# A change to a kernel

A Trainium2 kernel in raw Bass. Each change is traced through the code before it is run; then its result is given, and at the end why.

## The inputs

From the reference program:

~~~python
kernel_name = 'mk_xattn_ffn_d4_seqx_r8_194e41'
~~~

The reference program's inputs, by name, type and shape:

~~~text
x: float32 [64, 128, 128]
ctx_1024: float32 [64, 120, 128]
fside_BxSxS2_0: float32 [64, 128, 120]
mask_Bx1xSxS2_ik1: int32 [64, 1, 128, 120]
mask_BxSxS2_bk1: bool [64, 128, 120]
L0_xattn_Wq: float32 [128, 128]
L0_xattn_bq: float32 [128]
L0_xattn_Wk: float32 [128, 128]
L0_xattn_bk: float32 [128]
L0_xattn_Wv: float32 [128, 128]
L0_xattn_bv: float32 [128]
L0_xattn_Wo: float32 [128, 128]
L0_xattn_bo: float32 [128]
L0_xattn_distance_scaling: float32 []
L0_ffn_weight: float32 [128, 128]
L1_xattn_W_q: float32 [128, 128]
L1_xattn_b_q: float32 [128]
L1_xattn_W_k: float32 [128, 128]
L1_xattn_b_k: float32 [128]
L1_xattn_W_v: float32 [128, 128]
L1_xattn_b_v: float32 [128]
L1_xattn_W_o: float32 [128, 128]
L1_xattn_b_o: float32 [128]
L1_ffn_w1: float32 [512, 128]
L1_ffn_conv_w: float32 [512, 1, 3]
L1_ffn_conv_b: float32 [512]
L1_ffn_w2: float32 [128, 512]
L2_xattn_Wq: float32 [128, 128]
L2_xattn_Wk: float32 [128, 128]
L2_xattn_Wv: float32 [128, 128]
L2_xattn_Wo: float32 [128, 128]
L2_xattn_bo: float32 [128]
L2_ffn_W1: float32 [8, 128, 512]
L2_ffn_b1: float32 [8, 512]
L2_ffn_W2: float32 [8, 512, 128]
L2_ffn_b2: float32 [8, 128]
L3_xattn_Wq: float32 [128, 128]
L3_xattn_bq: float32 [128]
L3_xattn_Wk: float32 [128, 128]
L3_xattn_bk: float32 [128]
L3_xattn_Wv: float32 [128, 128]
L3_xattn_bv: float32 [128]
L3_ffn_ln1_weight: float32 [128]
L3_ffn_ln1_bias: float32 [128]
L3_ffn_ln2_weight: float32 [128]
L3_ffn_ln2_bias: float32 [128]
L3_ffn_qkv_weight: float32 [256, 128]
L3_ffn_proj_weight: float32 [128, 128]
L3_ffn_router_weight: float32 [128, 8]
L3_ffn_moe_w1: float32 [8, 128, 512]
L3_ffn_moe_w2: float32 [8, 512, 128]
~~~

## The kernel

This version passes the check below. Parts that the changes do not touch are left out, as marked.

~~~python
from contextlib import ExitStack
import numpy as np
import concourse.bass as bass
from concourse import mybir
F32 = mybir.dt.float32
BF16 = mybir.dt.bfloat16
F16 = mybir.dt.float16
I32 = mybir.dt.int32
U8 = mybir.dt.uint8
ALU = mybir.AluOpType
ACT = mybir.ActivationFunctionType
AX = mybir.AxisListType
P = 128
NB = 64
# ... lines 15 to 26 left out
ROUND = 1.5 * 2.0 ** 23
LAST = 4
_ORDER = [0, 10, 1, 11, 2, 12, 3, "ln1", "ln1b", 4, 13, "end"]
GO = {s: k + 1 for k, s in enumerate(_ORDER)}
if LAST < 4:
    GO["end"] = int(2 * LAST) + 2
W_IN = {0: 32, 1: 64, 2: 96, 3: 128, "ln1": 144, 4: 176, "ln2": 192}
G0 = 2 * NE * FC
def build(nc, d, out, last_stage=99):
    with ExitStack() as ctx:
# ... lines 37 to 39 left out
        h_all = sb("h_all", [P, NB, P])
        xT_all = sb("xT_all", [P, NB, P])
# ... lines 42 to 57 left out
        rows = sb("rows", [P, 2, P])
        stats = sb("stats", [P, NB, 6])
        rstd = sb("rstd", [P, NB])
        nmr = sb("nmr", [P, NB])
# ... lines 62 to 94 left out
        wconv = h_all[:, 0:12, :].rearrange("p a n -> p (a n)").rearrange("p (k n) -> p k n", k=3)
        convb = h_all[0:3, 12:14, :].rearrange("p a n -> p (a n)").bitcast(BF16)
        wscale = h_all[:, 16, :]
        w2q = h_all[:, 17:19, :].rearrange("p a n -> p (a n)").bitcast(BF16).rearrange("p (c n) -> p c n", c=FC)
        ternT = h_all[:, 19, 0:P // 2].bitcast(BF16)
        sm = sb("sm", [P, 12])
# ... lines 101 to 105 left out
        ra, rb, rc_, rd = (work[:, k, :].rearrange("p (s e) -> p s e", e=NE) for k in range(4))
        selbf = workb[:, 0, :]
        ps = ctx.enter_context(nc.psum_tensor("ps", [P, 8, 512], F32))
        a_ps = [ps[:, 0, :], ps[:, 1, :]]
        b_ps = [ps[:, 2:4, :].rearrange("p a n -> p (a n)"), ps[:, 4:6, :].rearrange("p a n -> p (a n)")]
        front, back = ps[:, 6, :], ps[:, 7, :]
        mT_ps = ps[:, 0, 0:64].bitcast(BF16)
        oT_ps = ps[:, 1, 0:P]
# ... lines 114 to 125 stand in the diff
        USES.update({n: [0, 1, 2, 3] for n in ("xn_ready", "xbo_ready", "ctx_in0", "ctx_in1")})
        USES.update({n: [0, 1, 3] for n in ("bias_ready", "bias_in0", "bias_in1")})
        USES.update({n: [0] for n in ("bln_ready", "biasf_ready")})
        USES.update({n: [0, 1, 2, 4] for n in ("oT_out", "oT_ready", "wo_ready", "rec_ready")})
        USES.update({n: [4] for n in ("u_in0", "u_in1", "y_out0", "y_out1")})
        USES.update({n: [10, 11, 12, 13] for n in ("f_xn", "f_T", "f_xT")})
        USES.update({n: [10, 11] for n in ("f_mm", "f_q", "f_qT", "f_qTs", "f_out")})
        USES.update({n: [11] for n in ("f_act", "f_nrm", "f_o", "f_scale")})
# ... lines 134 to 137 left out
        def bc(ap, n):
            return ap.unsqueeze(1).to_broadcast([ap.shape[0], n, ap.shape[1]])
# ... lines 140 to 148 left out
        def at(tensor, i):
            if isinstance(i, int):
                return tensor[:, i, :]
            return tensor[:, bass.ds(i, 1), :].rearrange("p a n -> p (a n)")
        def at4(tensor, t):
            return tensor[:, bass.ds(4 * t, 4), :]
        def col(tensor, i):
            return tensor[:, bass.ds(i, 1)]
        def steps(eng, body, n=NB, before=0, after=2):
# ... lines 158 to 162 left out
            with eng.Fori(0, turns) as t:
# ... lines 164 to 172 left out
        def _(sp):
            sp.dma_start(x[:], d["x"].rearrange("b s n -> s b n")).then_inc(S["x_init"], 16)
            sp.dma_start(cpack[:], d["cpack"]).then_inc(S["consts_in"], 16)
            sp.dma_start(xT_all[:, 0:4, :], d["bpack"]).then_inc(S["consts_in"], 16)
            sp.dma_start(xT_all[:, 4:4 + NH, :], d["selpack"]).then_inc(S["consts_in"], 16)
# ... lines 178 to 190 left out
            for e in range(NE):
                sp.dma_start(w2_sb[:, e, :, :],
                             d["L2_W2"][e].rearrange("(c p) n -> p c n", p=P)).then_inc(S["moe_w_in"], 16)
            def att_loads(s, I):
# ... lines 195 to 207 left out
                if s == 4:
                    for c in range(2):
                        sp.dma_start(xn[c * NB:(c + 1) * NB, j, :],
                                     u_dram[:, bass.ds(2 * num(I) + c, 1), :].rearrange("s a n -> s (a n)")
                                     ).then_inc(S[f"u_in{j}"], 16)
            def attention(s):
                if s:
                    sp.wait_ge(S["stage_go"], GO[s])
# ... lines 216 to 222 stand in the diff
                    i = num(I)
                    sp.wait_ge(S["T_ready"], nth("T_ready", s, i))
                    sp.sem_inc(S["sp_step"], 1)
                    if s in (0, 1, 3):
                        sp.wait_ge(S["bias_ready"], nth("bias_ready", s, i))
                    sp.sem_inc(S["sp_step"], 1)
                    att_loads(s, item(I, 2))
                reload((0, 0))
# ... lines 231 to 235 left out
                def store_y(I):
                    sp.wait_ge(S["x_done"], nth("x_done", s, num(I)))
                    sp.sem_inc(S["sp_step"], 1)
                    for c in range(2):
                        sp.dma_start(y_dram[:, bass.ds(2 * num(I) + c, 1), :].rearrange("s a n -> s (a n)"),
                                     y_sb[c * NB:(c + 1) * NB, I[1], :]).then_inc(S[f"y_out{I[1]}"], 16)
                steps(sp, body)
            for s in range(4):
                if s <= LAST:
                    attention(s)
            if LAST >= 4:
                sp.wait_ge(S["ffn2_done"], 1)
                sp.dma_start(w1_sb[:], d["L3_W1"].rearrange("e p f -> p e f")).then_inc(S["moe_w_in"], 16)
                for e in range(NE):
                    sp.dma_start(w2_sb[:, e, :, :],
# ... lines 251 to 263 stand in the diff
        @block.tensor
        def _(pe):
            pe.wait_ge(S["setup_dve"], 1)
            pe.transpose(ps[:, 0, 0:64].bitcast(BF16), workb[:, 0, 0:P], identb[:]).then_inc(S["setup_pe"], 1)
            pe.matmul(ps[:, 1, 0:P], onesf, work[:, 3, 0:P], start=True, stop=True)
            pe.matmul(ps[:, 2, 0:2], onesf, sm[:, 0:2], start=True, stop=True).then_inc(S["setup_pe"], 1)
            def attention(s):
                nk = nkeys(s)
                bias = {0: biasb, 1: biasb, 3: biasb}.get(s)
                def turn(I, first=False, out_read=False):
                    t, j = I
                    i = num(I)
                    if out_read and s != 3:
                        pe.wait_ge(S["x_done"], nth("x_done", s, i - 4))
                    if not first:
                        pe.wait_ge(S["vf_ready"], nth("vf_ready", s, i - 1))
                    if s < 4:
                        pe.wait_ge(S["xn_ready"], nth("xn_ready", s, i))
                        pe.wait_ge(S[f"ctx_in{j}"], nth_dma("ctx_in0", s, t))
                    else:
                        pe.wait_ge(S[f"u_in{j}"], 2 * nth_dma("u_in0", s, t))
                    mm = pe.transpose(front[:, 0:P], xn[:, j, :], ident)
                    if s < 4:
                        mm = pe.transpose(front[:, P:P + NC], ctx_sb[:, j, :], ident[0:NC, 0:NC])
                    mm.then_inc(S["T_ready"], 1)
# ... lines 289 to 302 left out
                def scores_by_query(I, first, groups):
                    t, j = I
                    i = num(I)
                    if 0 in groups:
                        pe.wait_ge(S["q_ready"], nth("q_ready", s, i))
                        pe.wait_ge(S["k_ready"], nth("k_ready", s, i))
                        if bias is not None:
                            pe.wait_ge(S["bias_ready"], nth("bias_ready", s, i))
                    b = biasb[:, j, 0:nk] if bias is not None else causalb[:, (0 if s == 2 else 1), 0:nk]
                    for g in groups:
                        if not (first and g < 2):
                            pe.wait_ge(S["max_ready"], nth("max_ready", s, i, g - 1, NG))
                        pe.matmul(a_ps[g % 2][:, 0:HG * nk], identb[:], bc(b, HG), start=True, stop=False)
# ... lines 316 to 322 left out
                def scores_by_key(I, first, k):
# ... lines 324 to 330 left out
                    if s == 0:
                        pe.matmul(o, biasf[:, j, 0:nk], bc(ident, NG), start=True, stop=False, skip_group_check=True)
                    else:
                        b = biasb[:, j, 0:nk] if bias is not None else causalb[:, (0 if s == 2 else 1), 0:nk]
                        pe.matmul(o, b, bc(identb[:], NG), start=True, stop=False, skip_group_check=True)
# ... lines 336 to 347 left out
                def values(I, first, half):
# ... lines 349 to 355 left out
                    for block in range(8 * half, 8 * half + 8):
                        h = block % NG * HG + block // NG
                        o, q = back[:, h * 27:h * 27 + 27], slice(block * P, (block + 1) * P)
# ... lines 359 to 376 left out
                def body(I, has):
                    now, done, last, nxt, far = I, item(I, -2), item(I, -1), item(I, 1), item(I, 2)
# ... lines 379 to 383 left out
                    if has(-2):
                        turn_out(done)
# ... lines 386 to 391 left out
                    if has(-2):
                        project_out(done)
# ... lines 394 to 399 left out
                    if has(2):
                        turn(far, False, has(-2))
# ... lines 402 to 410 left out
                pe.wait_ge(S["stage_go"], GO[s])
                pe.wait_ge(S["stage_w_in"], W_IN[s])
                turn((0, 0), True)
# ... lines 414 to 416 left out
                turn((0, 1))
# ... lines 418 to 421 left out
            def hadamard_ffn():
                pe.wait_ge(S["stage_go"], GO[10])
                with pe.Fori(0, NB // 4) as t:
# ... lines 425 to 441 left out
            def conv_ffn():
                def turn(I, used):
                    for k in range(2):
                        pair("f_xn", I, k)
                        if used and not k:
                            pair("f_xT", item(I, -1))
                        pe.transpose(ps[:, 6, k * P:(k + 1) * P], xn[:, 2 * I[1] + k, :], ident
                                     ).then_inc(S["f_T"], 1)
# ... lines 450 to 478 left out
                def body(I, has):
# ... lines 480 to 483 left out
                    if has(2):
                        turn(item(I, 2), has(1))
                    if has(0):
                        down(I, has(-1))
                pe.wait_ge(S["stage_go"], GO[11])
                steps(pe, body, NB // 2, 3, 1)
            def turn_all(s):
                with pe.Fori(0, NB // 4) as t:
# ... lines 492 to 495 left out
            def expert_ffn():
                pe.wait_ge(S["stage_go"], GO[12])
                turn_all(12)
                pe.wait_ge(S["f_xT"], nth("f_xT", 12, NB - 1))
                pe.wait_ge(S["moe_w_in"], 16 * NE)
                units = [(e, half) for e in range(NE) for half in range(2)]
                def up(u):
                    e, half = units[u]
                    rhs = xT_all[:, half * 32:half * 32 + 32, e * 16:e * 16 + 16]
# ... lines 505 to 523 left out
                with pe.Fori(0, NB // 4) as t:
# ... lines 525 to 527 left out
            def moe():
                turn_all_moe()
                pe.wait_ge(S["route_dve"], 1)
                pe.matmul(ps[:, 0, :], trib[:], selbf, start=True, stop=True)
                pe.matmul(ps[:, 1, :], onesb[:], selbf, start=True, stop=True).then_inc(S["route_pe"], 1)
                pe.wait_ge(S["route_dve"], 2)
                pe.wait_ge(S["moe_w_in"], 16 * (2 * NE + 1))
                def up(t, e):
                    rhs = at4(xT_all, t).rearrange("p a n -> p (a n)")
                    n = t * (NE * FC) + e * FC
                    for c in range(FC):
                        pe.wait_ge(S["f_gelu"], G0 + n + c + 1 - FC)
                        pe.matmul(ps[:, c, :], w1_sb[:, e, c * P:(c + 1) * P], rhs, start=True, stop=True
                                  ).then_inc(S["f_up"], 1)
                def down(t, e):
                    n = t * NE + e
                    pe.wait_ge(S["f_acc"], G0 // FC + n - 1)
                    pe.wait_ge(S["f_gelu"], G0 + (n + 1) * FC)
                    for r in range(4):
                        for c in range(FC):
                            mm = pe.matmul(ps[:, 4 + e % 2, r * P:(r + 1) * P], hid[:, e % 2, c, r * P:(r + 1) * P],
                                           w2_sb[:, e, c, :], start=c == 0, stop=c == FC - 1)
                    mm.then_inc(S["f_down"], 1)
                with pe.Fori(0, NB // 4) as t:
                    up(t, 0)
                    for e in range(NE):
                        if e + 1 < NE:
                            up(t, e + 1)
                        down(t, e)
            def turn_all_moe():
                with pe.Fori(0, NB // 4) as t:
# ... lines 559 to 562 left out
                    for j in range(4):
                        wait4("f_xT", 13, t, j)
                        pe.matmul(ps[:, 7, bass.ds((4 * t + j) * NE, NE)], work[:, j, 0:P], router[:],
                                  start=True, stop=True).then_inc(S["f_lg"], 1)
# ... lines 567 to 580 left out
            if LAST >= 4:
                attention(4)
                moe()
        @block.scalar
        def _(act):
            def sqrt_stats(n):
                act.wait_ge(S["sq_in"], n)
                act.activation(t1[:], t1[:], ACT.Sqrt).then_inc(S["sq_out"], 1)
            def attention(s):
# ... lines 590 to 595 left out
                def scale_q(I):
                    t, j = I
                    act.wait_ge(S["proj_ready"], nth("proj_ready", s, num(I)))
                    for g in range(NG):
                        ins = act.activation(qgrp[:, j, g, :], front[:, 0:P], ACT.Identity,
                                             bias=qbias[:, s, g:g + 1], scale=qscale[:, s, g:g + 1])
                    ins.then_inc(S["q_ready"], 1)
                def log_dist(I):
                    t, j = I
                    if s == 0:
                        act.wait_ge(S[f"bias_in{j}"], nth_dma("bias_in0", s, t))
                        act.activation(bln[:, j, :], braw[:, j, :], ACT.Ln, bias=sm[:, 11:12]
# ... lines 608 to 623 left out
                def norm_in(I, wait=True):
# ... lines 625 to 629 left out
                    act.activation(xn[:, j, :], at(x, num(I)), ACT.Identity, bias=col(nmr, num(I)),
                                   scale=col(rstd, num(I))).then_inc(S["xn_ready"], 1)
# ... lines 632 to 649 left out
                act.wait_ge(S["stage_go"], GO[s])
# ... lines 651 to 660 left out
            def turned(s, dst, pad=0):
                def f(t):
                    for j in range(4):
                        act.wait_ge(S["f_T"], nth("f_T", s, 4 * t + j))
                        act.copy(dst(t, j), ps[:, j, 0:P]).then_inc(S["f_xT"], 1)
# ... lines 666 to 671 left out
            def hadamard_ffn():
                act.wait_ge(S["stage_go"], GO[10])
                copy = turned(10, lambda t, j: work[:, j, 0:P])
                with act.Fori(0, NB // 4) as t:
                    copy(t)
                    quant_turned(10, t, P)
            def conv_ffn():
                def pair(name, I, k=1):
                    act.wait_ge(S[name], nth(name, 11, 2 * num(I) + k))
                def norm(I, used):
                    for k in range(2):
                        i = 2 * num(I) + k
                        if used:
                            pair("f_xn", item(I, -2), k)
                        act.activation(nrm[:, 2 * I[1] + k, :], at(x, i), ACT.Identity, bias=col(nmr, i),
                                       scale=col(rstd, i)).then_inc(S["f_nrm"], 1)
                def body(I, has):
                    if has(3):
                        norm(item(I, 3), has(1))
# ... lines 691 to 713 left out
                act.wait_ge(S["stage_go"], GO[11])
                steps(act, body, NB // 2, 3, 1)
            def expert_ffn():
                act.wait_ge(S["stage_go"], GO[12])
                copy = turned(12, lambda t, j: at(xT_all, 4 * t + j))
                with act.Fori(0, NB // 4) as t:
                    copy(t)
                for u in range(2 * NE):
                    if u >= 2:
                        act.wait_ge(S["f_down"], u - 1)
                    for c in range(FC):
# ... lines 725 to 730 stand in the diff
                    act.wait_ge(S["f_copied"], 4 * t + 4)
                    copy(t)
                act.wait_ge(S["route_act"], 1)
                act.activation(t2[:], t2[:], ACT.Exp).then_inc(S["route_act"], 1)
                with act.Fori(0, NB // 4) as t:
                    for e in range(NE):
                        n = t * NE + e
                        act.wait_ge(S["f_down"], G0 // FC + n - 1)
                        for c in range(FC):
                            act.wait_ge(S["f_up"], G0 + n * FC + c + 1)
                            act.activation(hid[:, e % 2, c, :], ps[:, c, :], ACT.Gelu).then_inc(S["f_gelu"], 1)
            sqrt_stats(1)
            if LAST >= 0:
                attention(0)
                sqrt_stats(2)
            if LAST >= 0.5:
                hadamard_ffn()
                sqrt_stats(3)
            if LAST >= 1:
                attention(1)
                sqrt_stats(4)
            if LAST >= 1.5:
                conv_ffn()
                sqrt_stats(5)
            if LAST >= 2:
                attention(2)
                sqrt_stats(6)
            if LAST >= 2.5:
                expert_ffn()
                sqrt_stats(7)
            if LAST >= 3:
# ... lines 762 to 768 stand in the diff
        @block.vector
        def _(dve):
            chain = [0]
            def link(ins):
                chain[0] += 1
                ins.then_inc(S["dve_step"], 1)
                dve.wait_ge(S["dve_step"], chain[0])
            class Loop:
                def __init__(self, times, per):
                    self.times, self.per, self.base = times, per, chain[0]
                    chain[0] += times * per
                def turn(self, t):
                    self.t, self.k = t, 0
                def mark(self, ins):
                    self.k += 1
                    ins.then_inc(S["dve_step"], 1)
                def hold(self):
                    dve.wait_ge(S["dve_step"], self.base + self.t * self.per + self.k)
                def end(self):
                    assert self.k == self.per, (self.k, self.per)
            go = [0]
            def let_go(ins):
                go[0] += 1
                ins.then_inc(S["stage_go"], 1)
            def finish_stats(n):
                me, mo, ve, vo = stats[:, :, 1], stats[:, :, 4], stats[:, :, 2], stats[:, :, 5]
                link(dve.tensor_tensor(t1[:], ve, vo, ALU.add))
                link(dve.tensor_tensor(t2[:], me, mo, ALU.subtract))
                link(dve.tensor_tensor(t2[:], t2[:], t2[:], ALU.mult))
                link(dve.tensor_scalar(t1[:], t1[:], 1.0 / P, EPS, ALU.mult, ALU.add))
                link(dve.scalar_tensor_tensor(t1[:], t2[:], 0.25, t1[:], ALU.mult, ALU.add))
                dve.tensor_tensor(t2[:], me, mo, ALU.add).then_inc(S["sq_in"], 1)
                dve.wait_ge(S["sq_in"], n)
                dve.wait_ge(S["sq_out"], n)
                link(dve.reciprocal(rstd[:], t1[:]))
                ins = dve.scalar_tensor_tensor(nmr[:], t2[:], -0.5, rstd[:], ALU.mult, ALU.mult)
                link_go(ins)
            def link_go(ins):
                go[0] += 1
                ins.then_inc(S["stage_go"], 1)
                dve.wait_ge(S["stage_go"], go[0])
            def normalise(dst, i, src=x):
                return dve.tensor_scalar(dst, at(src, i), col(rstd, i), col(nmr, i), ALU.mult, ALU.add)
            def bn(i, src=x):
                o = stats[:, i, :] if isinstance(i, int) else stats[:, bass.ds(i, 1), :].rearrange("p a n -> p (a n)")
                return dve.bn_stats(o, at(src, i))
            def all_stats(src):
                with dve.Fori(0, NB) as t:
                    bn(t, src).then_inc(S["dve_step"], 1)
                chain[0] += NB
                dve.wait_ge(S["dve_step"], chain[0])
            dve.wait_ge(S["consts_in"], 16 * N_CONSTS)
            link(dve.tensor_copy(identb[:], cpack[:, 0:P]))
            dve.tensor_copy(causalb[:], xT_all[:, 0:2, :])
            dve.tensor_copy(trib[:], xT_all[:, 2, :])
            dve.tensor_copy(onesb[:], xT_all[:, 3, :])
            dve.tensor_copy(selb[:], xT_all[:, 4:4 + NH, :])
# ... lines 826 to 829 left out
            dve.memset(sm[:, 11:12], 1e-9)
            for s in range(5):
                dve.tensor_scalar(qscale[:, s, :], groupmask, QSCALE[s], None, ALU.mult)
                dve.tensor_scalar(qbias[:, s, :], groupmask, cols[:, 2 * s:2 * s + 1], QSCALE[s], ALU.mult, ALU.mult)
            link(dve.scalar_tensor_tensor(dscale[:], dscale[:], -1.0, dscale[:], ALU.mult, ALU.min))
            dve.wait_ge(S["weights_in"], 16 * N_WEIGHTS)
            w0, w1, w2 = work[:, 0, 0:P], work[:, 1, :], work[:, 2, :]
            dve.tensor_reduce(sm[:, 0:1], w1, AX.X, ALU.add, apply_absolute_value=True)
            dve.tensor_reduce(sm[:, 1:2], w2, AX.X, ALU.add, apply_absolute_value=True)
            link(dve.tensor_reduce(sm[:, 2:3], w0, AX.X, ALU.add, apply_absolute_value=True))
            link(dve.tensor_scalar(sm[:, 2:3], sm[:, 2:3], 1.0 / P, 1e-5, ALU.mult, ALU.max))
            link(dve.reciprocal(sm[:, 3:4], sm[:, 2:3]))
            dve.tensor_scalar(work[:, 3, 0:P], ident, sm[:, 2:3], None, ALU.mult)
            link(dve.tensor_scalar(work[:, 3, P:2 * P], w0, sm[:, 3:4], 0.5, ALU.mult, ALU.is_gt))
            link(dve.tensor_scalar(work[:, 3, 2 * P:3 * P], w0, sm[:, 3:4], -0.5, ALU.mult, ALU.is_lt))
            dve.tensor_tensor(workb[:, 0, 0:P], work[:, 3, P:2 * P], work[:, 3, 2 * P:3 * P], ALU.subtract
                              ).then_inc(S["setup_dve"], 1)
            dve.wait_ge(S["setup_pe"], 2)
            dve.tensor_copy(ternT, ps[:, 0, 0:64].bitcast(BF16))
            dve.tensor_copy(wscale, ps[:, 1, 0:P])
            link(dve.tensor_scalar(sm[:, 4:6], ps[:, 2, 0:2], 1.0 / (P * FF), 1e-5, ALU.mult, ALU.max))
            link(dve.reciprocal(sm[:, 6:8], sm[:, 4:6]))
            for k, w in ((0, w1), (1, w2)):
                link(dve.tensor_scalar(w, w, sm[:, 6 + k:7 + k], ROUND, ALU.mult, ALU.add))
                link(dve.tensor_scalar(w, w, -ROUND, -1.0, ALU.add, ALU.max))
            link(dve.tensor_scalar(w1, w1, 1.0, sm[:, 4:5], ALU.min, ALU.mult))
            link(dve.tensor_scalar(w2q.rearrange("p c n -> p (c n)"), w2, 1.0, None, ALU.min))
            for k in range(3):
                link(dve.tensor_tensor(wconv[:, k, :], w1, ex[:, 0, k * FF:(k + 1) * FF], ALU.mult))
            bias_left = ex[0:3, 1, 0:FF]
            link(dve.tensor_copy(convb, bias_left))
            for r in range(2):
                link(dve.scalar_tensor_tensor(bias_left, convb, behind[0:3, r:r + 1], bias_left, ALU.mult, ALU.add))
                link(dve.tensor_copy(convb, bias_left))
            dve.wait_ge(S["x_init"], 16)
            all_stats(x)
            finish_stats(1)
            def attention(s):
                nk = nkeys(s)
                def keys(I):
# ... lines 870 to 872 left out
                    dve.scalar_tensor_tensor(
                        kblk[:, j, 0:HG * nk].rearrange("p (a n) -> p a n", a=HG), bc(front[:, P:P + nk], HG),
                        cols[:, 2 * s + 1:2 * s + 2], bl(inmask, nk), ALU.add, ALU.mult
                    ).then_inc(S["k_ready"], 1)
                def values_in(I, used, out=False):
# ... lines 878 to 883 left out
                    dve.tensor_tensor(vf[0:nk, j, :], front[0:nk, 2 * P:3 * P], rows[0:nk, 0, :], ALU.add
# ... lines 885 to 908 left out
                def divide(I):
# ... lines 910 to 913 left out
                    dve.tensor_reduce(pv, back[:, 0:NH * 27].rearrange("p (h a e) -> p h e a", h=NH, a=3),
                                      AX.X, ALU.add).then_inc(S["osum_ready"], 1)
                    dve.wait_ge(S["osum_ready"], nth("osum_ready", s, i))
                    if s == 3:
                        dve.tensor_scalar(rec[:, j, :], pv[:, :, 8], 1e-6, None, ALU.add).then_inc(S["eps_ready"], 1)
# ... lines 919 to 921 left out
                        dve.scalar_tensor_tensor(rec[:, j, :], negmax[:, j, :], -MASKED / 2, rec[:, j, :],
                                                 ALU.is_lt, ALU.mult).then_inc(S["eps_ready"], 1)
# ... lines 924 to 927 left out
                    dve.tensor_tensor(o_sb[:, j, :].rearrange("p (h e) -> p h e", e=DH), pv[:, :, 0:DH],
                                      bl(rec[:, j, :], DH), ALU.mult).then_inc(S["o_ready"], 1)
                def nth_o(i, k):
                    return i * 3 + k
                def add_out(I):
                    t, j = I
                    i = num(I)
                    if s == 3:
                        dve.wait_ge(S["o_ready"], nth("o_ready", s, i))
                        ins = dve.tensor_tensor(at(x, i), o_sb[:, j, :], at(x, i), ALU.add)
                    elif s < 3:
                        dve.wait_ge(S["wo_ready"], nth("wo_ready", s, i))
                        dve.wait_ge(S["xbo_ready"], nth("xbo_ready", s, i))
                        ins = dve.tensor_tensor(at(x, i), front[:, 3 * P:4 * P], at(x, i), ALU.add)
                    else:
                        dve.wait_ge(S["wo_ready"], nth("wo_ready", s, i))
                        ins = dve.tensor_copy(y_sb[:, j, :], front[:, 3 * P:4 * P])
                    ins.then_inc(S["x_done"], 1)
                def new_stats(I):
                    i = num(I)
                    if s < 4:
                        dve.wait_ge(S["x_done"], nth("x_done", s, i))
                        bn(i).then_inc(S["dve_step"], 1)
                def body(I, has):
                    done, last, nxt = item(I, -2), item(I, -1), item(I, 1)
                    if has(-2):
                        divide(done)
# ... lines 955 to 960 left out
                    if has(-2):
                        if s == 4 and has(-4):
                            dve.wait_ge(S[f"y_out{done[1]}"], 2 * nth_dma("y_out0", 4, done[0] - 1))
                        add_out(done)
# ... lines 965 to 968 left out
                    if has(-2):
                        new_stats(done)
# ... lines 971 to 973 left out
                dve.wait_ge(S["stage_w_in"], W_IN[s])
# ... lines 975 to 979 left out
                if s < 4:
                    chain[0] += NB
                    dve.wait_ge(S["dve_step"], chain[0])
            def quantise(n, src, k0, hi, tmp, dst, mark, hold, out, dequant=False):
                for j in range(n):
                    mark(dve.tensor_reduce(sc[:, k0 + j, 0:1], src(j), AX.X, ALU.max, apply_absolute_value=True))
                hold()
                for j in range(n):
                    mark(dve.tensor_scalar(sc[:, k0 + j, 1:2], sc[:, k0 + j, 0:1], 1e-5, 1.0 / hi, ALU.max, ALU.mult))
                hold()
                for j in range(n):
                    mark(dve.reciprocal(sc[:, k0 + j, 2:3], sc[:, k0 + j, 1:2]))
                hold()
                for j in range(n):
                    mark(dve.tensor_scalar(tmp(j), src(j), sc[:, k0 + j, 2:3], ROUND, ALU.mult, ALU.add))
                hold()
                for j in range(n):
                    if dequant:
                        ins = dve.tensor_scalar(dst(j), tmp(j), -ROUND, sc[:, k0 + j, 1:2], ALU.add, ALU.mult)
                    else:
                        ins = dve.tensor_scalar(dst(j), tmp(j), -ROUND, None, ALU.add)
                    ins.then_inc(out, 1)
            def hadamard_ffn():
                L = Loop(NB // 4, 4 * 4 + 4 + 4 + 4)
                with dve.Fori(0, NB // 4) as t:
                    L.turn(t)
                    for j in range(4):
                        normalise(xn[:, j, :], 4 * t + j).then_inc(S["f_xn"], 1)
                    dve.wait_ge(S["f_mm"], nth("f_mm", 10, 4 * t + 3))
                    quantise(4, lambda j: ps[:, j, P:2 * P], 0, 7.0, lambda j: work[:, j, 0:P],
                             lambda j: workb[:, j, 0:P], L.mark, L.hold, S["f_q"])
                    for j in range(4):
                        dve.wait_ge(S["f_out"], nth("f_out", 10, 4 * t + j))
                        L.mark(dve.scalar_tensor_tensor(work[:, j, P:2 * P], ps[:, j, 384:512], sc[:, j, 1:2],
                                                        wscale, ALU.mult, ALU.mult))
                    L.hold()
                    for j in range(4):
                        L.mark(dve.tensor_tensor(at(x, 4 * t + j), work[:, j, P:2 * P], at(x, 4 * t + j), ALU.add))
                    L.hold()
                    for j in range(4):
                        L.mark(bn(4 * t + j))
                    L.end()
                dve.wait_ge(S["dve_step"], chain[0])
            def conv_ffn():
                def pair(name, I, k=1):
                    dve.wait_ge(S[name], nth(name, 11, 2 * num(I) + k))
                def quantised(name, I, **kw):
                    k = [0]
                    def mark(ins):
                        k[0] += 1
                        ins.then_inc(S[name], 1)
                    def hold():
                        dve.wait_ge(S[name], num(I) * 8 + k[0])
                    quantise(2, mark=mark, hold=hold, **kw)
                    assert k[0] == 8
                def quantise_x(I, used):
# ... lines 1036 to 1039 left out
                    quantised("qx_step", I, src=lambda k: nrm[:, j + k, :], k0=4 + j, hi=127.0,
                              tmp=lambda k: nrm[:, j + k, :], dst=lambda k: xn[:, j + k, :],
                              out=S["f_xn"], dequant=True)
                def quantise_hidden(I, used):
# ... lines 1044 to 1047 left out
                    quantised("qh_step", I, src=lambda k: work[:, j + k, :], k0=j, hi=127.0,
                              tmp=lambda k: work[:, j + k, :], dst=lambda k: workb[:, j + k, :],
                              out=S["f_q"])
                    for k in range(2):
                        dve.tensor_scalar(sc[:, j + k, 3:4], sc[:, j + k, 1:2], sm[:, 5:6], None, ALU.mult
                                          ).then_inc(S["f_scale"], 1)
                def add_out(I):
                    j = 2 * I[1]
                    for k in range(2):
# ... lines 1057 to 1059 left out
                        dve.scalar_tensor_tensor(at(x, i), ps[:, 5, k * P:(k + 1) * P], sc[:, j + k, 3:4],
                                                 at(x, i), ALU.mult, ALU.add).then_inc(S["f_o"], 1)
                    for k in range(2):
                        pair("f_o", I, k)
                        bn(2 * num(I) + k).then_inc(S["dve_step"], 1)
# ... lines 1065 to 1072 left out
                chain[0] += NB
                dve.wait_ge(S["dve_step"], chain[0])
            def expert_ffn():
                with dve.Fori(0, NB // 4) as t:
                    for j in range(4):
                        dve.wait_ge(S["f_T"], nth("f_T", 12, 4 * t + j - 4))
                        normalise(xn[:, j, :], 4 * t + j).then_inc(S["f_xn"], 1)
                for u in range(2 * NE):
                    e, half = u // 2, u % 2
                    dve.wait_ge(S["f_down"], u + 1)
                    dve.tensor_scalar(h_all[:, half * 32:half * 32 + 32, e * 16:e * 16 + 16],
                                      ps[:, 4 + u % 2, :].rearrange("p (b n) -> p b n", n=16),
                                      b2c[:, e:e + 1], None, ALU.add).then_inc(S["f_acc"], 1)
                L = Loop(NB // 4, 8)
                with dve.Fori(0, NB // 4) as t:
                    L.turn(t)
                    for j in range(4):
                        dve.wait_ge(S["f_backT"], 4 * t + j + 1)
                        L.mark(dve.tensor_tensor(at(x, 4 * t + j), ps[:, j, 0:P], at(x, 4 * t + j), ALU.add))
                    L.hold()
                    dve.sem_inc(S["f_back"], 4)
                    for j in range(4):
# ... lines 1095 to 1128 stand in the diff
                with dve.Fori(0, NB // 4) as t:
                    L.turn(t)
                    for j in range(4):
                        dve.wait_ge(S["f_T"], nth("f_T", 13, 4 * t + j - 4))
                        L.mark(normalise(xn[:, j, :], 4 * t + j, h_all))
                    L.hold()
                    L.mark(dve.tensor_tensor(xn[:], xn[:], bc(rows[:, 0, :], 4), ALU.mult))
                    L.hold()
                    dve.tensor_tensor(xn[:], xn[:], bc(rows[:, 1, :], 4), ALU.add).then_inc(S["f_xn"], 4)
                    L.end()
                dve.wait_ge(S["f_lg"], NB)
                dve.wait_ge(S["f_cp"], 2 * NB)
                lg = ps[:, 7, :].rearrange("p (s e) -> p s e", e=NE)
                m1, m2, top = t1[:], t2[:], nmr[:]
                def pick(logits, m, sel):
                    link(dve.tensor_reduce(m, logits, AX.X, ALU.max))
                    link(dve.tensor_tensor(sel, logits, bl(m, NE), ALU.is_ge))
                    link(dve.tensor_tensor(sel, sel, bc(descend, NB), ALU.mult))
# ... lines 1147 to 1149 left out
                link(dve.scalar_tensor_tensor(rb, ra, MASKED, lg, ALU.mult, ALU.add))
                pick(rb, m2, rc_)
                link(dve.tensor_tensor(selbf.rearrange("p (s e) -> p s e", e=NE), ra, rc_, ALU.add))
                dve.tensor_tensor(m2, m2, m1, ALU.subtract).then_inc(S["route_dve"], 1)
                dve.wait_ge(S["route_dve"], 1)
                dve.sem_inc(S["route_act"], 1)
                dve.wait_ge(S["route_act"], 2)
                link(dve.tensor_scalar(m1, m2, 1.0, None, ALU.add))
                link(dve.reciprocal(m1, m1))
                link(dve.tensor_tensor(m2, m2, m1, ALU.mult))
                link(dve.tensor_tensor(ra, ra, bl(m1, NE), ALU.mult))
                link(dve.tensor_tensor(rc_, rc_, bl(m2, NE), ALU.mult))
                link(dve.tensor_tensor(coef, ra, rc_, ALU.add))
                dve.wait_ge(S["route_pe"], 1)
                total = ps[:, 1, :].rearrange("p (s e) -> p s e", e=NE)
                link(dve.tensor_copy(ra, total))
                old, new = ra, rb
                k = 1
                while k < NB:
                    link(dve.tensor_tensor(new[:, k:, :], old[:, k:, :], old[:, :NB - k, :], ALU.add))
                    link(dve.tensor_copy(new[:, 0:k, :], old[:, 0:k, :]))
                    old, new = new, old
                    k *= 2
                link(dve.tensor_tensor(new, old, total, ALU.subtract))
# ... lines 1174 to 1179 stand in the diff
                    for e in range(NE):
                        dve.wait_ge(S["f_down"], G0 // FC + t * NE + e + 1)
                        for r in range(4):
                            i = 4 * t + r
                            L.mark(dve.scalar_tensor_tensor(
                                at(x, i), ps[:, 4 + e % 2, r * P:(r + 1) * P],
                                coef[:, bass.ds(i, 1), e:e + 1].rearrange("p a n -> p (a n)"), at(x, i),
                                ALU.mult, ALU.add))
                        L.hold()
                        dve.sem_inc(S["f_acc"], 1)
                    L.end()
                link_go(dve.memset(sm[:, 9:10], 0.0))
# ... lines 1192 to 1212 left out
            if LAST >= 4:
                hidden_in()
                attention(4)
                moe()
        @block.gpsimd
        def _(pool):
            def settled():
                pool.sem_inc(S["pool_step"], 1)
            def attention(s):
                nk = nkeys(s)
                def bias(I, used):
# ... lines 1224 to 1229 left out
                    if s == 0:
                        pool.wait_ge(S["bln_ready"], nth("bln_ready", s, i))
                        settled()
                        pool.tensor_scalar(biasf[:, j, :], bln[:, j, :], dscale[:, 0:1], None, ALU.mult
# ... lines 1234 to 1241 left out
                    pool.tensor_scalar(biasb[:, j, :], raw, 0.0, MASKED, ALU.is_equal, ALU.mult
# ... lines 1243 to 1261 left out
                def add_bo(I):
                    i = num(I)
                    if s < 3:
                        pool.wait_ge(S["xn_ready"], nth("xn_ready", s, i))
                        pool.tensor_tensor(at(x, i), at(x, i), rows[:, 1, :], ALU.add).then_inc(S["xbo_ready"], 1)
                    if s == 3:
                        pool.wait_ge(S["xn_ready"], nth("xn_ready", s, i))
                def body(I, has):
                    if has(1):
                        bias(item(I, 1), has(-1))
# ... lines 1272 to 1274 left out
                pool.wait_ge(S["stage_go"], GO[s])
                pool.wait_ge(S["stage_w_in"], W_IN[s])
                bias((0, 0), False)
                steps(pool, body)
            def expert_back():
                pool.wait_ge(S["f_acc"], 2 * NE)
                with pool.Fori(0, NB // 4) as t:
                    for j in range(4):
# ... lines 1283 to 1288 stand in the diff
                        pool.wait_ge(S["f_xT"], nth("f_xT", 13, 4 * t + j))
                        settled()
                        pool.tensor_copy(at(xT_all, 4 * t + j), work[:, j, 0:P]).then_inc(S["f_cp"], 1)
                    for j in range(4):
                        pool.wait_ge(S["f_cp"], NB + 4 * t + j + 1)
                        pool.wait_ge(S["f_lg"], 4 * t + j + 1)
                        pool.sem_inc(S["f_copied"], 1)
            pool.sem_inc(S["f_back"], 4)
            pool.sem_inc(S["f_copied"], 4)
# ... lines 1298 to 1300 left out
                attention(1)
            if LAST >= 2:
                attention(2)
            if LAST >= 2.5:
                expert_back()
                pool.wait_ge(S["stage_go"], GO[12] + 1)
                pool.sem_inc(S["ffn2_done"], 1)
            if LAST >= 3:
# ... lines 1309 to 1314 stand in the diff
    from concourse.bass_utils import run_bass_kernel_spmd as run
    a = {n: np.ascontiguousarray(v) for n, v in inputs.items()}
    f = np.float32
    eye = np.eye(P, dtype=f)
    had = np.array([[1.0]])
    while had.shape[0] < P:
        had = np.block([[had, had], [had, -had]])
    had = (had / np.sqrt(P)).astype(f)
# ... lines 1323 to 1349 left out
    rows = np.stack([np.stack(v) for v in (
# ... lines 1351 to 1353 left out
    arrays = {
        "x": a["x"], "ctx": a["ctx_1024"], "dist": a["fside_BxSxS2_0"],
        "mask1": a["mask_Bx1xSxS2_ik1"].reshape(NB, P, NC), "mask3": a["mask_BxSxS2_bk1"],
        "cpack": cpack, "bpack": bpack, "selpack": selpack, "wm": wm, "cols": cols, "rows": rows,
# ... lines 1358 to 1373 left out
~~~

## The check

Each version is built for the chip and then run in the instruction-level simulator with its race detector on. The run must end, and the outputs must be finite and agree with the reference within bounds. A version can fail by a data race, a semaphore race, a deadlock, NaN or inf, wrong values, a read of memory that it has not written, or a refusal by the build. The simulator fills memory that was never written with NaN and refuses most reads of bytes that still belong to an earlier tile.

## Change 1, to the kernel above

~~~diff
--- before.py
+++ after.py
@@ -114,12 +114,12 @@
         u_dram = nc.dram_tensor("u_dram", [NB, P, P], F32, kind="Internal").ap()
         y_dram = nc.dram_tensor("y_dram", [NB, P, P], F32, kind="Internal").ap()
         names = """consts_in weights_in stage_w_in u_out ctx_in0 ctx_in1 bias_in0 bias_in1 u_in0 u_in1
-            y_out0 y_out1 y_in moe_w_in out_done stage_go sq_in sq_out dve_step setup_dve setup_pe
+            y_out0 y_out1 y_in0 y_in1 y_in2 y_in3 moe_w_in out_done stage_go sq_in sq_out dve_step setup_dve setup_pe
             xn_ready T_ready xcT_ready proj_ready vproj_ready vf_ready v1_ready vleft_ready v2_ready vparts_ready osum_ready el_ready q_ready k_ready bln_ready
             biasf_ready bias_ready a_ready max_ready mparts_ready mT_out mT_ready b_ready e_ready pv_ready rec_ready eps_ready
             o_ready oT_out oT_ready wo_ready xbo_ready x_done
             f_nrm f_o f_scale qx_step qh_step f_xn f_T f_xT f_mm f_q f_qT f_qTs f_out f_act f_up f_gelu f_down f_acc f_cp f_back f_backT
-            f_lg f_copied u_made y_added x_init pool_step route_dve route_pe route_act ffn2_done sp_step""".split()
+            f_lg f_copied h_ready un_ready u_made y_added x_added x_init pool_step route_dve route_pe route_act ffn2_done sp_step""".split()
         S = {n: ctx.enter_context(nc.semaphore(n)) for n in names}
         ATT = [0, 1, 2, 3, 4]
         USES = {n: ATT for n in names}
@@ -216,7 +216,7 @@
                 sp.dma_start(wm[:], d["wm"][s].rearrange("m p n -> p m n")).then_inc(S["stage_w_in"], 16)
                 sp.dma_start(rows[:], d["rows"][s].unsqueeze(0).to_broadcast([P, 2, P])).then_inc(S["stage_w_in"], 16)
                 if s == 4:
-                    sp.wait_ge(S["u_out"], 16)
+                    sp.wait_ge(S["u_out"], 64)
                 att_loads(s, (0, 0))
                 att_loads(s, (0, 1))
                 def reload(I):
@@ -251,13 +251,17 @@
                                  d["L3_W2"][e].rearrange("(c p) n -> p c n", p=P)).then_inc(S["moe_w_in"], 16)
                 sp.wait_ge(S["stage_go"], GO["ln1"])
                 sp.dma_start(rows[:], d["rows"][5].unsqueeze(0).to_broadcast([P, 2, P])).then_inc(S["stage_w_in"], 16)
-                sp.wait_ge(S["u_made"], 1)
-                sp.dma_start(u_dram.rearrange("s b n -> b s n"), xT_all[:]).then_inc(S["u_out"], 16)
+                for c in range(4):
+                    sp.wait_ge(S["u_made"], NB // 16 * (c + 1))
+                    part = slice(c * NB // 4, (c + 1) * NB // 4)
+                    sp.dma_start(u_dram[part].rearrange("s b n -> b s n"), xT_all[:, part, :]).then_inc(S["u_out"], 16)
                 attention(4)
                 for j in range(2):
                     sp.wait_ge(S[f"y_out{j}"], 2 * nth_dma("y_out0", 4, NB // 2 - 1))
                 sp.dma_start(rows[:], d["rows"][6].unsqueeze(0).to_broadcast([P, 2, P])).then_inc(S["stage_w_in"], 16)
-                sp.dma_start(xT_all[:], y_dram.rearrange("s b n -> b s n")).then_inc(S["y_in"], 16)
+                for c in range(4):
+                    part = slice(c * NB // 4, (c + 1) * NB // 4)
+                    sp.dma_start(xT_all[:, part, :], y_dram[part].rearrange("s b n -> b s n")).then_inc(S[f"y_in{c}"], 16)
             sp.wait_ge(S["stage_go"], GO["end"])
             sp.dma_start(out.rearrange("b s n -> s b n"), x[:]).then_inc(S["out_done"], 16)
             sp.wait_ge(S["out_done"], 16)
@@ -725,6 +729,16 @@
                         act.wait_ge(S["f_up"], u * FC + c + 1)
                         act.activation(hid[:, u % 2, c, :], ps[:, c, :], ACT.Gelu_apprx_tanh,
                                        bias=b1c[:, u // 2, c:c + 1]).then_inc(S["f_gelu"], 1)
+            def hidden_in():
+                def norm(dst, src, done):
+                    with act.Fori(0, NB) as t:
+                        act.activation(at(dst, t), at(src, t), ACT.Identity, bias=col(nmr, t),
+                                       scale=col(rstd, t)).then_inc(S[done], 1)
+                act.wait_ge(S["stage_go"], GO["ln1"])
+                norm(h_all, x, "h_ready")
+                sqrt_stats(9)
+                act.wait_ge(S["stage_go"], GO["ln1b"])
+                norm(xT_all, h_all, "un_ready")
             def moe():
                 copy = turned(13, lambda t, j: work[:, j, 0:P])
                 with act.Fori(0, NB // 4) as t:
@@ -762,7 +776,7 @@
                 attention(3)
                 sqrt_stats(8)
             if LAST >= 4:
-                sqrt_stats(9)
+                hidden_in()
                 attention(4)
                 sqrt_stats(10)
                 moe()
@@ -1095,34 +1109,36 @@
                         L.mark(bn(4 * t + j))
                     L.end()
                 dve.wait_ge(S["dve_step"], chain[0])
-            def wide(fn):
-                with dve.Fori(0, NB // 4) as t:
-                    fn(t).then_inc(S["dve_step"], 1)
-                chain[0] += NB // 4
-                dve.wait_ge(S["dve_step"], chain[0])
             def hidden_in():
                 with dve.Fori(0, NB) as t:
-                    normalise(at(h_all, t), t).then_inc(S["dve_step"], 1)
+                    dve.wait_ge(S["h_ready"], t + 1)
+                    bn(t, h_all).then_inc(S["dve_step"], 1)
                 chain[0] += NB
                 dve.wait_ge(S["dve_step"], chain[0])
-                all_stats(h_all)
                 finish_stats(9)
-                with dve.Fori(0, NB) as t:
-                    normalise(at(xT_all, t), t, h_all).then_inc(S["dve_step"], 1)
+                dve.wait_ge(S["stage_w_in"], W_IN["ln1"])
+                L = Loop(NB // 4, 1)
+                with dve.Fori(0, NB // 4) as t:
+                    L.turn(t)
+                    dve.wait_ge(S["un_ready"], 4 * t + 4)
+                    L.mark(dve.tensor_tensor(at4(xT_all, t), at4(xT_all, t), bc(rows[:, 0, :], 4), ALU.mult))
+                    L.hold()
+                    dve.tensor_tensor(at4(xT_all, t), at4(xT_all, t), bc(rows[:, 1, :], 4), ALU.add
+                                      ).then_inc(S["u_made"], 1)
+                    L.end()
+                dve.wait_ge(S["u_made"], NB // 4)
+                link_go(dve.memset(sm[:, 9:10], 0.0))
+            def moe():
+                for c in range(4):
+                    dve.wait_ge(S[f"y_in{c}"], 16)
+                    with dve.Fori(c * NB // 16, (c + 1) * NB // 16) as t:
+                        dve.tensor_tensor(at4(h_all, t), at4(h_all, t), at4(xT_all, t), ALU.add
+                                          ).then_inc(S["y_added"], 1)
+                        dve.wait_ge(S["y_added"], t + 1)
+                        for j in range(4):
+                            bn(4 * t + j, h_all).then_inc(S["dve_step"], 1)
                 chain[0] += NB
                 dve.wait_ge(S["dve_step"], chain[0])
-                dve.wait_ge(S["stage_w_in"], W_IN["ln1"])
-                wide(lambda t: dve.tensor_tensor(at4(xT_all, t), at4(xT_all, t), bc(rows[:, 0, :], 4), ALU.mult))
-                wide(lambda t: dve.tensor_tensor(at4(xT_all, t), at4(xT_all, t), bc(rows[:, 1, :], 4), ALU.add))
-                ins = dve.memset(sm[:, 10:11], 0.0)
-                ins.then_inc(S["u_made"], 1)
-                dve.wait_ge(S["u_made"], 1)
-                link_go(dve.memset(sm[:, 9:10], 0.0))
-            def moe():
-                dve.wait_ge(S["y_in"], 16)
-                wide(lambda t: dve.tensor_tensor(at4(h_all, t), at4(h_all, t), at4(xT_all, t), ALU.add))
-                wide(lambda t: dve.tensor_tensor(at4(x, t), at4(x, t), at4(h_all, t), ALU.add))
-                all_stats(h_all)
                 finish_stats(10)
                 dve.wait_ge(S["stage_w_in"], W_IN["ln2"])
                 L = Loop(NB // 4, 5)
@@ -1174,6 +1190,7 @@
                 link(dve.tensor_tensor(new, new, ps[:, 0, :].rearrange("p (s e) -> p s e", e=NE), ALU.add))
                 link(dve.scalar_tensor_tensor(coef, new, float(CAP), coef, ALU.is_lt, ALU.mult))
                 dve.sem_inc(S["route_dve"], 1)
+                dve.wait_ge(S["x_added"], NB)
                 L = Loop(NB // 4, 4 * NE)
                 with dve.Fori(0, NB // 4) as t:
                     L.turn(t)
@@ -1283,6 +1300,12 @@
                         pool.wait_ge(S["f_back"], 4 * t + j + 1)
                         settled()
                         pool.tensor_copy(work[:, j, 0:P], at(h_all, 4 * t + j)).then_inc(S["f_cp"], 1)
+            def add_hidden():
+                with pool.Fori(0, NB // 4) as t:
+                    pool.wait_ge(S["y_added"], t + 1)
+                    for j in range(4):
+                        i = 4 * t + j
+                        pool.tensor_tensor(at(x, i), at(x, i), at(h_all, i), ALU.add).then_inc(S["x_added"], 1)
             def keep_turned():
                 with pool.Fori(0, NB // 4) as t:
                     for j in range(4):
@@ -1309,6 +1332,7 @@
                 attention(3)
             if LAST >= 4:
                 attention(4)
+                add_hidden()
                 keep_turned()
 def kernel(**inputs):
     import concourse.bacc as bacc
~~~

### Trace

Step 1. Hunks in the diff's order.
- - Names: `y_in` becomes `y_in0..3`; `h_ready`, `un_ready` and `x_added` are new; `y_added` was already listed.
- SP stage 4: the `u_out` wait goes from 16 to 64.
- SP: the store to `u_dram` is cut into four parts, each behind a `u_made` wait; the load of `y_dram` into `xT_all` is cut into four, one semaphore each.
- ACT: a new `hidden_in` writes `h_all` from `x`, runs `sqrt_stats(9)`, then writes `xT_all` from `h_all`. It replaces the bare `sqrt_stats(9)`.
- DVE: `wide` is removed; `hidden_in` keeps the statistics and the scale and shift by `rows`; `moe` adds y in four parts and no longer adds `h_all` into `x`.
- DVE `moe`: a wait on `x_added` is added before the combine loop.
- Pool: a new `add_hidden` does `x += h_all` before `keep_turned`.

Step 2. Is the `stage_go` numbering still right? `_ORDER` gives `"ln1"` 8, `"ln1b"` 9, stage 4 10, stage 13 11, `"end"` 12. `finish_stats(8)` raises it to 8, `finish_stats(9)` to 9, the closing `link_go` of `hidden_in` to 10, `finish_stats(10)` to 11, and the closing `link_go` of `moe` to 12. The sequence matches, and only DVE increments it.

Step 3. First ACT pass: `act.wait_ge(S["stage_go"], GO["ln1"])`, then `h_all[t]` from `x[t]`, `nmr`, `rstd`. Is every input complete? `nmr` is the instruction that carries the increment to 8. `rstd` is linked before it. `x` was last written by stage 3's `add_out`; `new_stats` waits `x_done`, and DVE waits `dve_step` over all 64 `bn` before `finish_stats(8)`. All inputs are ordered. The old bytes of `h_all` were last read by Pool's `expert_back`, whose copies lead to `f_backT` and DVE's additions in stage 12, long before go 8.

Step 4. DVE's `bn(t, h_all)` waits `h_ready` t+1. At t=0 it waits 1, at t=31 it waits 32, at t=63 it waits 64. ACT is one strict FIFO producer, so value t+1 covers slot t. No other engine increments `h_ready`. The `bn` outputs go to `stats`, last read in `finish_stats(8)`, which ended in a waited go.

Step 5. Could `finish_stats(9)` overwrite `rstd` or `nmr` while ACT still reads them? DVE has passed `h_ready` 64, so all 64 activations are complete. Then `sq_in` reaches 9, ACT takes the root of `t1`, `sq_out` reaches 9, and the reciprocal follows. ACT reaches `sqrt_stats(9)` without waiting on anything later, so there is no cycle.

Step 6. Second ACT pass reads `h_all`, which ACT itself wrote. The Trainium skill's Vector page warns that same-engine read-after-write needs a semaphore; is there one here? ACT's writes give `h_ready` 64, DVE waits for it, DVE raises go 9, and ACT waits `GO["ln1b"]`. The chain is complete. The write of `xT_all` follows the expert matmuls of stage 12, whose results DVE consumed before stage 3.

Step 7. DVE's `Loop(NB // 4, 1)`: at t=0 it waits `un_ready` 4, multiplies slots 0..3, holds base+1, adds and raises `u_made` to 1. At t=7 it waits 32 and holds base+8. At t=15 it waits 64, holds base+16 and raises `u_made` to 16. One mark per turn satisfies `end`. The base includes the 64 `bn` increments and `finish_stats`' links. `rows` is guarded by `W_IN["ln1"]` = 144, and SP loads those rows after go 8 only.

Step 8. SP's parts: NB//16 is 4, so part c waits 4, 8, 12, 16 and reads slots 16c..16c+15, which turns 4c..4c+3 finished. While part 0 is being stored, DVE works on slots 16 and above, and ACT's pass over slots 0..15 was covered by `un_ready`. The DMA page warns that several DMAs on one semaphore make intermediate values meaningless. Is any used? The only wait on `u_out` is 64, the full sum of four, so every part has landed before `u_in` loads read `u_dram`.

Step 9. Stage 4 on SP reloads `rows` after go 10; DVE reaches that increment after `dve.wait_ge(S["u_made"], NB // 4)`, so the last add has read its rows. The memset carries the increment and is the only later instruction.

Step 10. The four `y_dram` loads write `xT_all`. Its last readers are the `u_out` DMAs, which the 64 wait covers on the same SP program. The source was stored by `y_out0/1`, waited for in full. Each part has its own semaphore with a wait of 16, which is what that page asks for DMAs in flight together.

Step 11. DVE `moe`: part c runs t from 4c to 4c+3. Part 0 starts at t=0 with y_added 1; part 2 runs t=8..11 with values 9..12; part 3 ends at t=15 with 16. Is the counter continuous across the four loops? `t + 1` uses the global index, so yes. Each add is waited before its four `bn` read `h_all`. The 64 `dve_step` increments match `chain[0] += NB`. Writing `h_all` here follows ACT's second pass, closed by `un_ready` 64.

Step 12. Pool's `add_hidden` waits y_added t+1, then reads `h_all` slots 4t..4t+3 and updates `x`. All operands are SBUF fp32, legal for that engine. Each tensor op touches its own slot, and no Pool core reads what another wrote. DVE meanwhile only reads those `h_all` slots; its later writes are in other slots. Who else uses `x`? The printed combine loop does, behind `dve.wait_ge(S["x_added"], NB)`: 16×4 = 64 increments, total awaited. The output store follows go 12.

Step 13. `keep_turned` writes `xT_all` on Pool. Could DVE still read y from it? Pool has waited y_added 16 in `add_hidden`, so all DVE additions are complete. A deadlock through `f_copied`? ACT's copies wait for Pool, and Pool's `add_hidden` needs only `y_added`, which precedes `finish_stats(10)`. Nothing loops back.

Step 14. Values: ACT's Identity with scale `rstd` and bias `nmr` is the same affine as `normalise`. `x` gains h plus y before the expert terms, as before. Nothing printed still calls `wide` or names the single `y_in`. Six added semaphores leave the total below the 256 on the core, of which some are reserved. `at` and `col` take the loop variable through `bass.ds`, on ACT as in `norm_in`.

Step 15. Left-out lines could hide another use of `h_all`, `xT_all` or `y_added`; nothing printed shows one. The riskiest new access is Pool's read-modify-write of `x` beside DVE's combine, closed by `dve.wait_ge(S["x_added"], NB)`; next is ACT's reread of `h_all`, closed by `GO["ln1b"]`. No fault was found, so the forecast is a pass.

Verdict before the run: it passes the check (chance of passing: 88 in 100).

### Result

The version passed the check.

## Why change 1 passed

A near version failed with a semaphore race:

~~~text
SemaphoreRace: DVE (I-15355) waits for semaphore $112 y_in >= 16, which can be met by SP (I-812) (incremented it to 16) and also by SP (I-815) (incremented it to 64): on hardware the wait may pass after either.
~~~

From that version to this one:

~~~diff
--- before.py
+++ after.py
@@ -115,5 +115,5 @@
         y_dram = nc.dram_tensor("y_dram", [NB, P, P], F32, kind="Internal").ap()
         names = """consts_in weights_in stage_w_in u_out ctx_in0 ctx_in1 bias_in0 bias_in1 u_in0 u_in1
-            y_out0 y_out1 y_in moe_w_in out_done stage_go sq_in sq_out dve_step setup_dve setup_pe
+            y_out0 y_out1 y_in0 y_in1 y_in2 y_in3 moe_w_in out_done stage_go sq_in sq_out dve_step setup_dve setup_pe
             xn_ready T_ready xcT_ready proj_ready vproj_ready vf_ready v1_ready vleft_ready v2_ready vparts_ready osum_ready el_ready q_ready k_ready bln_ready
             biasf_ready bias_ready a_ready max_ready mparts_ready mT_out mT_ready b_ready e_ready pv_ready rec_ready eps_ready
@@ -262,5 +262,5 @@
                 for c in range(4):
                     part = slice(c * NB // 4, (c + 1) * NB // 4)
-                    sp.dma_start(xT_all[:, part, :], y_dram[part].rearrange("s b n -> b s n")).then_inc(S["y_in"], 16)
+                    sp.dma_start(xT_all[:, part, :], y_dram[part].rearrange("s b n -> b s n")).then_inc(S[f"y_in{c}"], 16)
             sp.wait_ge(S["stage_go"], GO["end"])
             sp.dma_start(out.rearrange("b s n -> s b n"), x[:]).then_inc(S["out_done"], 16)
@@ -1131,5 +1131,5 @@
             def moe():
                 for c in range(4):
-                    dve.wait_ge(S["y_in"], 16 * (c + 1))
+                    dve.wait_ge(S[f"y_in{c}"], 16)
                     with dve.Fori(c * NB // 16, (c + 1) * NB // 16) as t:
                         dve.tensor_tensor(at4(h_all, t), at4(h_all, t), at4(xT_all, t), ALU.add
~~~

The easiest place to break is the hand-over of the four `y_dram` loads to DVE. SP issues them back to back with no wait between them, so all four can be in flight together.

The near version had them share `y_in` and let DVE `moe` wait `16 * (c + 1)`. Its message says the wait for 16 can be met by SP I-812, which made it 16, and also by I-815, which made it 64. These are likely the first and last part loads, since the message does not print them.

The message says that the wait may pass after either, and the Trainium skill's DMA page gives the mechanism: a DMA's 16 increments come from up to 16 engines that finish independently, so a shared count can reach 16 on early increments of later loads while part 0 is still landing. DVE would then add stale `xT_all` bytes into `h_all`.

The passing version gives each load its own `S[f"y_in{c}"]` and waits `16` on it, the full count of one DMA. `u_out` also has four DMAs on one semaphore, but its only printed wait is 64, their total, so no partial sum is awaited there.

The trace in hindsight. The forecast was right. Step 10 decided it: "Each part has its own semaphore with a wait of 16". Step 8 had applied the same rule to `u_out`, where 64 is the sum of four.

The counts agree on recount: go 8 to 12, `u_made` 4, 8, 12, 16, `y_added` 9 to 12 in part 2, `x_added` 64, and six semaphores net.

Step 15 ranked Pool's update of `x` as riskiest, while the near run failed at the loads of step 10. Its doubt about left-out lines touching `h_all`, `xT_all` or `y_added` is settled for the simulator by the pass; the chip was not run.

To carry over. When one DMA is split into several that are in flight together, check every wait on their semaphore: a shared one is safe for the total of all of them, and for less only where every increment that the wait does not count is ordered after the wait or after the increments that it counts; otherwise a wait for each part needs a semaphore for each part.
